# A change to a kernel

A Trainium2 kernel in raw Bass for eight cores. Each change is traced through the code before it is run; then its result is given, and at the end why.

## The inputs

From the reference program:

~~~python
kernel_name = 'mk_seq_postln_d1_jaxref_1024_54949a'
def setup_inputs(seed: int = 0):
    np.random.seed(seed)
    _w = jnp.asarray
    def _L0_attn_setup():
        import jax, jax.numpy as jnp
        import numpy as np
        DT = 1.0
        N_HEAD = 16
        key = jax.random.key(seed)
        ks = jax.random.split(key, 10)
        B, T, D = (2, 2048, 1024)
        s = 1.0 / np.sqrt(D)
        return {'x': jax.random.normal(ks[0], (B, T, D), dtype=jnp.float32), 'Wq': jax.random.uniform(ks[1], (D, D), jnp.float32, -s, s), 'bq': jnp.zeros((D,), jnp.float32), 'Wk': jax.random.uniform(ks[2], (D, D), jnp.float32, -s, s), 'bk': jnp.zeros((D,), jnp.float32), 'Wv': jax.random.uniform(ks[3], (D, D), jnp.float32, -s, s), 'bv': jnp.zeros((D,), jnp.float32), 'Wo': jax.random.uniform(ks[4], (D, D), jnp.float32, -s, s), 'bo': jnp.zeros((D,), jnp.float32), 'alpha': jnp.float32(0.01)}
    _L0_attn_in = _L0_attn_setup()
    def _L0_ffn_setup():
        import jax, jax.numpy as jnp
        import numpy as np
        BLOCK = 16
        _GRID = jnp.array([0.0, 0.5, 1.0, 1.5, 2.0, 3.0, 4.0, 6.0], dtype=jnp.float32)
        _MID = jnp.array([0.25, 0.75, 1.25, 1.75, 2.5, 3.5, 5.0], dtype=jnp.float32)
        def fp4_quant_dequant(x):
            shape = x.shape
            xb = x.reshape(shape[:-1] + (shape[-1] // BLOCK, BLOCK))
            scale = jnp.max(jnp.abs(xb), axis=-1, keepdims=True) / 6.0
            scale = jnp.maximum(scale, jnp.float32(1e-12))
            xn = xb / scale
            idx = jnp.searchsorted(_MID, jnp.abs(xn))
            q = _GRID[idx] * jnp.sign(xn) * scale
            return q.reshape(shape)
        def fp4_linear(x, w):
            xq = fp4_quant_dequant(x)
            wq = fp4_quant_dequant(w)
            return jnp.einsum('bsk,nk->bsn', xq, wq)
        key = jax.random.key(seed)
        k1, k2, k3, k4 = jax.random.split(key, 4)
        H, I = (1024, 2816)
        x = jax.random.normal(k1, (4, 4096, H), dtype=jnp.float32)
        w_gate = jax.random.normal(k2, (I, H), dtype=jnp.float32) * 0.02
        w_up = jax.random.normal(k3, (I, H), dtype=jnp.float32) * 0.02
        w_down = jax.random.normal(k4, (H, I), dtype=jnp.float32) * 0.02
        return {'x': x, 'w_gate': w_gate, 'w_up': w_up, 'w_down': w_down}
    _L0_ffn_in = _L0_ffn_setup()
    _d = {
        "L0_attn_x": _L0_attn_in["x"],
        "L0_attn_Wq": _L0_attn_in["Wq"],
        "L0_attn_bq": _L0_attn_in["bq"],
        "L0_attn_Wk": _L0_attn_in["Wk"],
        "L0_attn_bk": _L0_attn_in["bk"],
        "L0_attn_Wv": _L0_attn_in["Wv"],
        "L0_attn_bv": _L0_attn_in["bv"],
        "L0_attn_Wo": _L0_attn_in["Wo"],
        "L0_attn_bo": _L0_attn_in["bo"],
        "L0_attn_alpha": _L0_attn_in["alpha"],
        "L0_ffn_w_gate": _L0_ffn_in["w_gate"],
        "L0_ffn_w_up": _L0_ffn_in["w_up"],
        "L0_ffn_w_down": _L0_ffn_in["w_down"],
    }
    _x0 = _d["L0_attn_x"]
    _d["L0_attn_x"] = jax.random.normal(jax.random.fold_in(jax.random.key(seed), 1), (8, 2048, 1024), dtype=_x0.dtype)
    del _x0
    return _d
~~~

## The kernel

This version passes the check below. Parts that the changes do not touch are left out, as marked.

~~~python
import numpy as np
import concourse.bass as bass
import concourse.mybir as mybir
from concourse.bass_utils import run_bass_kernel_spmd
from contextlib import ExitStack
F32 = mybir.dt.float32
BF16 = mybir.dt.bfloat16
U16 = mybir.dt.uint16
AF = mybir.ActivationFunctionType
ALU = mybir.AluOpType
AX = mybir.AxisListType
T = 2048
D = 1024
NP = 8
NTT = T // 128
NCT = D // 128
QC = 512
NQC = T // QC
I_FF = 2816
HF = I_FF // 2
NIT = I_FF // 128
EPS = 1e-5
S_MUL = 2.0 ** 63 / 6.0
S_MIN = 1e-12 * 2.0 ** 63
X_MUL = (1.0 - 2.0 ** -24) * 2.0 ** -63
Q_MUL = 2.0 ** 63
class Sem:
    def __init__(self, nc, es, name):
        self.h = es.enter_context(nc.semaphore(name))
        self.n = 0
class Tok:
    def __init__(self, sem, at, seq):
        self.sem = sem
        self.at = at
        self.seq = seq
        self.val = None
class Prog:
    ENGS = ("tensor", "vector", "scalar", "gpsimd", "sync")
    def __init__(self):
        self.ops = {e: [] for e in self.ENGS}
        self.own = {}
        self.seq = 0
    def op(self, eng, at, fn, waits=(), sem=None, k=1, signal=True):
        self.seq += 1
        if sem is None and signal:
            sem = self.own[eng]
        tok = Tok(sem, at, self.seq) if sem is not None else None
        waits = [t for t in waits if t is not None]
        for t in waits:
            assert (t.at, t.seq) < (at, self.seq), (eng, t.at, at)
        self.ops[eng].append((at, self.seq, fn, waits, sem, k, tok))
        return tok
    def finish(self):
        for eng in self.ENGS:
            self.ops[eng].sort(key=lambda o: (o[0], o[1]))
            for (_, _, _, _, sem, k, tok) in self.ops[eng]:
                if sem is not None:
                    sem.n += k
                    tok.val = sem.n
    def emit(self, eng, e):
        done = {}
        for (_, _, fn, waits, sem, k, _) in self.ops[eng]:
# ... lines 63 to 73 left out
def build_program():
    nc = bass.Bass("TRN2", target_bir_lowering=False)
    dram = lambda n, s, dt=F32, kind="ExternalInput": nc.dram_tensor(n, s, dt, kind=kind).ap()
# ... lines 77 to 101 left out
    with es:
        for e, n in (("tensor", "sT"), ("vector", "sV"), ("scalar", "sA"), ("gpsimd", "sG")):
            p.own[e] = Sem(nc, es, n)
        sem = lambda n: Sem(nc, es, n)
        sems = lambda n, k: [Sem(nc, es, f"{n}{i}") for i in range(k)]
        BASE = 16384
        KB = 1024
        def sb(name, cols, dt, off):
            size = cols * (4 if dt == F32 else 2)
            assert off % 32 == 0 and BASE + off + size <= 229344, (name, off, size)
            return nc.alloc_sbuf_tensor_at(name, [128, cols], dt, offset=BASE + off).ap()
        O_C = 0
        O_X = 17 * KB
        O_AT = O_X + 32 * KB
        O_R1 = O_AT + 32 * KB
        O_R2 = O_R1 + 44 * KB
        O_EV = O_R2 + 48 * KB
        O_QZ = O_EV + 10 * KB
# ... lines 120 to 123 left out
        nhalf = sb("nhalf", 1, F32, O_C + 128)
# ... lines 125 to 134 left out
        VW = NTT * 4 * 144
        Vt = [sb("V0", VW, BF16, O_R1 + 16 * KB), sb("V1", VW, BF16, O_R2)]
        VV = [v.rearrange("p (k n d) -> p k n d", n=4, d=144) for v in Vt]
        KT = [sb("KT0", T, BF16, O_R1 + 34 * KB), sb("KT1", T, BF16, O_R2 + 18 * KB)]
        QR = [[sb(f"Q{i}{n}", QC, BF16, o + n * KB) for n in range(4)]
              for i, o in enumerate((O_R2 + 22 * KB, O_R2 + 26 * KB, O_R1 + 38 * KB))]
        PTR = 5
        PT = [sb(f"PT{i}", 2 * QC, BF16, O_R2 + (30 + 2 * i) * KB) for i in range(PTR)]
        SD = [sb(f"SD{i}", 2 * QC, F32, O_R2 + (40 + 4 * i) * KB) for i in range(2)]
# ... lines 144 to 146 left out
        cD = sb("cD", 8, F32, O_C + 192)
        cR = sb("cR", 8, F32, O_C + 224)
# ... lines 149 to 153 left out
        ring = [sb(f"ring{i}", D, F32, O_X + 4 * KB * i) for i in range(4)]
        wo = sb("wos", NCT * D, BF16, O_X + 16 * KB).rearrange("p (c d) -> p c d", d=D)
        wdT = sb("wdT", NIT * D, BF16, O_X + 20 * KB).rearrange(
            "p (q i d) -> p q i d", i=NIT, d=128)
# ... lines 158 to 160 left out
        O_Z = O_R1 + 88 * KB
# ... lines 162 to 165 left out
        hqT = [sb(f"hqT{i}", I_FF, BF16, O_Z + 26624 + 5632 * i).rearrange(
            "p (i t) -> p i t", t=128) for i in range(2)]
        wrow = [sb(f"wrow{i}", D, F32, O_QZ + 4 * KB * i) for i in range(5)] + ring
        W_SLOT = [5, 6, 7, 8] + [(0, 1, 2, 3, 4, 5)[k % 6] for k in range(NTT - 4)]
        assert O_QZ == O_Z + 14 * KB
        stat2 = sb("stat2", 64, F32, O_C + 3 * KB)
# ... lines 172 to 176 left out
        ps = es.enter_context(nc.psum_tensor("ps", [128, 4096], F32)).ap()
# ... lines 178 to 182 left out
        TE, DV, AC, PO, SP = "tensor", "vector", "scalar", "gpsimd", "sync"
        op = p.op
        def quant_chain(src, xn, o, F, r, s):
            nb = F // 16
            blk = lambda a: a.rearrange("p (b k) -> p b k", k=16)
            bc = lambda a: a.unsqueeze(2).broadcast_to([128, nb, 16])
            r, s = r[:, 0:nb], s[:, 0:nb]
            hi = xn.bitcast(U16)[:, 1::2]
            u = o.bitcast(U16)
            k = F / 1024.0
            return [
                (1.22 * k, lambda e: e.tensor_reduce(
                    out=r, in_=blk(src), axis=AX.X, op=ALU.max, apply_absolute_value=True)),
                (0.22, lambda e: e.tensor_scalar(
                    out=s, in0=r, scalar1=S_MUL, scalar2=S_MIN, op0=ALU.mult, op1=ALU.max)),
                (0.56 * k, lambda e: e.reciprocal(out=r, in_=s)),
                (1.23 * k, lambda e: e.scalar_tensor_tensor(
                    out=blk(xn), in0=blk(src), scalar=X_MUL, in1=bc(r),
                    op0=ALU.mult, op1=ALU.mult)),
                (0.69 * k, lambda e: e.tensor_scalar(
                    out=u, in0=hi, scalar1=32.0, scalar2=None, op0=ALU.add)),
                (0.43 * k, lambda e: e.tensor_scalar(
                    out=u, in0=u, scalar1=0xFFC0, scalar2=None, op0=ALU.bitwise_and)),
                (1.23 * k, lambda e: e.scalar_tensor_tensor(
                    out=blk(o), in0=blk(o), scalar=Q_MUL, in1=bc(s),
                    op0=ALU.mult, op1=ALU.mult)),
            ]
# ... lines 210 to 213 left out
        def load_x(c, a):
            t_x[c] = op(PO, a, lambda e: e.dma_start(
                out=xT[:, c], in_=xT_h[c].rearrange("p (c t) -> p c t", t=QC)),
                sem=d_x[c], k=16)
        def load_qk(hp, a, free):
            s = hp % 2
            for w, h in ((0, wq_h), (1, wk_h)):
                t_w[hp] = op(PO, a, lambda e, w=w, h=h: e.dma_start(
                    out=wqk[s][w], in_=h[hp].rearrange("p (c m) -> p c m", m=128)),
                    [free], sem=d_w[s], k=16)
        def load_v(g, a, free):
            t_v[g] = op(PO, a, lambda e: e.dma_start(
                out=wvs, in_=wv_h[g].rearrange("p (c m) -> p c m", m=512)),
                [free], sem=d_v, k=16)
# ... lines 228 to 266 left out
        t2 = op(DV, -95.5, lambda e: e.scalar_tensor_tensor(
            out=tab, in0=tab, scalar=-1.0, in1=tab, op0=ALU.mult, op1=ALU.max), [t_i])
        t3 = op(AC, -95, lambda e: e.activation(
            out=tab, in_=tab, func=AF.Exp, scale=aneg[:, 0:1]), [t1, t2])
# ... lines 271 to 288 left out
        NU = len(units)
        def at(u, j):
            return 16 * u + j
# ... lines 292 to 297 left out
        BUF = [(j - (j > 7)) % 2 for j in range(16)]
        durs = []
        def dv(a, dur, fn, waits):
            durs.append((a, dur))
            return op(DV, a, fn, waits)
        first_jobs = []
        for c in range(NQC):
# ... lines 305 to 328 left out
        PB, DB = 4, 5
# ... lines 330 to 339 left out
        def put_proj(job, keys, bi=PB):
# ... lines 341 to 398 left out
            if kind == "V" and g == 0 and tt == NTT - 1:
                load_v(1, ke + 0.1, tok)
        def score(u, kt, half, n, q0, q1, out, a, need, signal):
            hp, r0 = units[u][0], 64 * half
            return op(TE, a, lambda e: e.matmul(
                out=out, lhsT=KT[hp % 2][r0:r0 + 64, kt * 128:(kt + 1) * 128],
                rhs=QR[u % 3][n][r0:r0 + 64, q0:q1], start=True, stop=True,
                tile_position=(r0, 0)), need, signal=signal)
        def put_score(u, j, nominal):
# ... lines 408 to 431 left out
            if st[0] == "N":
                order = (1, 0) if j % 4 == 0 else (0, 1)
                for half in order:
                    tk = score(u, st[1], half, n, 0, 512, pt[:, half * 512:half * 512 + 512],
                               k0, need if half == order[0] else [], half == order[1])
            else:
                q0 = 256 if j == 3 else 0
                for i, k in enumerate(st[1:]):
                    for half in range(2):
                        c0 = 512 * half + 256 * i
                        tk = score(u, k, half, n, q0, q0 + 256, pt[:, c0:c0 + 256], k0,
                                   need if i + half == 0 else [], i + half == 2)
            s_tok[(u, j)] = (tk, k0)
            free_at[buf] = 1e9
            if j % 4 == 1:
                n = b // 2
                old = sd_exp[n]
                km = max(k0 + 0.3, old.at + 0.02 if old is not None else -1e9)
                x0 = 128 * (1 - b % 2)
                f = dv(km, 0.69, lambda e: e.tensor_tensor(
                    out=SD[n][:, 512 * (b % 2):512 * (b % 2) + 512].rearrange(
                        "p (h q) -> p h q", h=2),
                    in0=dt.rearrange("p (h q) -> p h q", h=2),
                    in1=toep[:, x0:x0 + 256].unsqueeze(1).broadcast_to([128, 2, 256]),
                    op=ALU.mult), [tok, t_tab, old, t_bo if u == 0 else None])
                bfree[DB] = ([f], km)
                s_tok[(u, 8 * n + 7)] = (f, km)
            slot_last[hp] = tk
            q_last[u] = tk
# ... lines 461 to 465 left out
        ex_last = [-50.0]
        av_at = [-50.0]
        def put_exp(u, j):
            hp, qc = units[u]
            st = steps[u][j]
            exp_put.add((u, j))
            tok, a0 = s_tok[(u, j)]
            k0 = max(ex_last[0] + 0.02, at(u, j) + 1.0, a0 + 0.05)
            ri = pt_n[0] % PTR
            pt_n[0] += 1
            if pt_free[ri] is not None:
                k0 = max(k0, pt_free[ri].at + 0.02)
            ex_last[0] = k0
            need = [tok, pt_free[ri], t_tab]
            if st[0] == "D":
                f = op(AC, k0, lambda e: e.activation(
                    out=PT[ri], in_=SD[j // 8], func=AF.Exp), need)
                sd_exp[j // 8] = f
            else:
                src = sc_ps[BUF[j]]
                if st[0] == "N":
                    m = 4 * qc - st[1] - 1 if st[1] < 4 * qc else st[1] - 4 * qc - 4
                    scl = (sclB if st[1] < 4 * qc else sclA)[:, m:m + 1]
                    f = op(AC, k0, lambda e: e.activation(
                        out=PT[ri], in_=src, func=AF.Exp, scale=scl), need)
                else:
                    for i in range(2):
                        m = 1 - i if j == 3 else i
                        scl = (sclB if j == 3 else sclA)[:, m:m + 1]
                        part = lambda t, i=i: t.rearrange("p (h q) -> p h q", h=2)[
                            :, :, 256 * i:256 * i + 256]
                        f = op(AC, k0, lambda e, scl=scl, part=part: e.activation(
                            out=part(PT[ri]), in_=part(src), func=AF.Exp, scale=scl),
                            need if i == 0 else [], signal=i == 1)
                free_tok[BUF[j]], free_at[BUF[j]] = [f], k0
            g = hp // 4
            first, last = j == 0, j == 15
            need = [f] + [v_tok[(g, k)] for k in st[1:]] + [t_one if u == 0 and first else None]
            ka = max([k0 + (1.5 if first else 0.5), av_at[0] + 0.02]
                     + [t.at + 0.02 for t in need if t is not None])
            if first and u > 0:
                need = need + evac[u - 1]
                ka = max([ka] + [t.at + 0.02 for t in evac[u - 1]])
            if st[0] == "N":
                prods = [(h, st[1], 512 * h, 0, 512) for h in range(2)]
            else:
                q0 = 256 if j in (3, 15) else 0
                prods = [(h, k, 512 * h + 256 * i if st[0] == "F" else 256 * h + 512 * i, q0, 256)
                         for i, k in enumerate(st[1:]) for h in range(2)]
            for i, (h, k, c0, q0, w) in enumerate(prods):
                tok = op(TE, ka, lambda e, h=h, k=k, c0=c0, q0=q0, w=w: e.matmul(
                    out=ps_ab[h][:, q0:q0 + w], lhsT=VV[g][:, k, hp % 4, 8 * h:8 * h + 128],
                    rhs=PT[ri][:, c0:c0 + w], start=first, stop=j > 12,
                    skip_group_check=True), need if i == 0 else [], signal=i == len(prods) - 1)
            av_at[0] = ka
            pt_free[ri] = tok
            av_last[hp] = tok
            if last:
                put_norm(u, ka, tok)
        d_n1 = sem("dN1")
        d_n2 = sem("dN2")
        d_n3 = sem("dN3")
        d_n4 = sem("dN4")
        recip = [None]
        def put_norm(u, ka, av):
            hp, qc = units[u]
            s = u % 2
            ev = []
            for half in range(2):
                ev.append(dv(ka + 0.1 + 0.01 * half, 0.68, lambda e, half=half: e.tensor_copy(
                    out=AVs[s][half], in_=ps_ab[half]), [av, norm.get(u - 2)]))
            evac[u] = ev
            for half, row in enumerate((64, 56)):
                t1 = op(PO, ka + 0.5, lambda e, half=half, row=row: e.dma_start(
                    out=den_d[s:s + 1, half * QC:(half + 1) * QC],
                    in_=AVs[s][half][row:row + 1, :]), ev, sem=d_n1, k=16)
            t2 = op(PO, ka + 0.6, lambda e: e.dma_start(
                out=cD, in_=den_d[s].rearrange("(p j) -> p j", j=8)), [t1, recip[0]],
                sem=d_n2, k=16)
            t3 = dv(ka + 5.5, 0.15, lambda e: e.reciprocal(out=cR, in_=cD), [t2, rec_st[0]])
            recip[0] = t3
            t4 = op(PO, ka + 5.6, lambda e: e.dma_start(
                out=rec_d[s].rearrange("(p j) -> p j", j=8), in_=cR), [t3], sem=d_n3, k=16)
            rec_st[0] = t4
            for half in range(2):
                t5 = op(PO, ka + 5.7, lambda e, half=half: e.dma_start(
                    out=recD[64 * half:64 * half + 64, :],
                    in_=rec_d[s:s + 1, half * QC:(half + 1) * QC].broadcast_to([64, QC])),
                    [t4, norm.get(u - 1)], sem=d_n4, k=16)
            km = ka + 14.0 if u < NU - 1 else ka + 14.0 + 9.0
            for half in range(2):
                lo = slice(64 * half, 64 * half + 64)
                norm[u] = dv(km + 0.1 * half, 0.68, lambda e, half=half, lo=lo: e.tensor_tensor(
                    out=attnT[lo, hp, qc * QC:(qc + 1) * QC], in0=AVs[s][half][lo, :],
                    in1=recD[lo, :], op=ALU.mult), [t5])
        rec_st = [None]
        for i, job in enumerate(first_jobs):
            put_proj(job, [-48.0 + 2.0 * i] * 8, bi=(4, 5, 0, 1, 2, 3)[i % 6])
        for i in range(2):
            free_tok[i] = bfree[2 * i][0] + bfree[2 * i + 1][0]
            free_at[i] = max(bfree[2 * i][1], bfree[2 * i + 1][1])
        exps = [(u, j) for u in range(NU) for j in range(16)]
        xi = 0
        def drain(cond):
            nonlocal xi
            while cond():
                put_exp(*exps[xi])
                xi += 1
        seq = []
        for u in range(NU):
            for j in range(16):
                if steps[u][j][0] != "D":
                    seq.append((at(u, j) - 0.98, "S", u, j))
            n = len(jobs[u])
            for i, job in enumerate(jobs[u]):
                b_ = at(u, 4 * (i * 4 // n) + 0.6)
                seq.append((b_, "P", job, [b_ + x for x in (0, 0, 0, 1, 1, 1, 2, 2)]))
        seq.sort(key=lambda t: t[0])
        for nominal, kind, a_, b_ in seq:
            if kind == "P":
                put_proj(a_, b_)
            else:
                drain(lambda: free_at[BUF[b_]] > 1e8
                      or a_ > 0 and b_ % 4 == 0 and (a_ - 1, 8 * (b_ // 8) + 7) not in exp_put)
                put_score(a_, b_, nominal)
        drain(lambda: xi < len(exps))
        A_END = ex_last[0] + 4.0
        t_attn = [norm[u] for u in range(NU - 4, NU)]
        wg_r = wg_h.rearrange("(n q) c -> n q c", q=128)
        wu_r = wu_h.rearrange("(n q) c -> n q c", q=128)
        wd_r = wd_h.rearrange("(n q) i -> n q i", q=128)
        chunks = []
        for n in range(NIT):
            chunks.append((wg_r[n], wgs_d[n], D))
            chunks.append((wu_r[n], wus_d[n], D))
        for n in range(8):
            for h in range(2):
                chunks.append((wd_r[n, :, h * HF:(h + 1) * HF],
                               wds_d[n, :, h * HF:(h + 1) * HF], HF))
        d_wl = sems("dWL", 2)
        d_wt = sems("dWT", 2)
        d_ws = sems("dWS", 2)
        U_US, P_US = 1.27, 0.95
        t_of = lambda a: a * U_US if a > 0 else a * P_US
        k_of = lambda t: t / U_US if t > 0 else t / P_US
        durs.sort()
        def fill_gaps(slack):
            t, i, out, ka = t_of(-18.0), 0, [], -18.0
            while i < len(durs) and durs[i][0] <= ka:
                i += 1
            for _, _, F in chunks:
                for d, _ in quant_chain(wst[0][:, 0:F], wst[0][:, 0:F], wqo[0][:, 0:F], F, qr, qs):
                    while i < len(durs) and t + d > t_of(durs[i][0]) + slack:
                        t = max(t, t_of(durs[i][0])) + durs[i][1]
                        ka = durs[i][0]
                        i += 1
                    nk = durs[i][0] if i < len(durs) else 1e9
                    ka = max(ka + 1e-5, min(k_of(t), nk - 0.005))
                    out.append((ka, k_of(t)))
                    t += d
            return out, k_of(t)
        for slack in (0.2, 0.4, 0.6, 0.8, 1.0, 1.5, 2.0, 3.0, 5.0, 8.0):
            places, q_end = fill_gaps(slack)
# ... lines 629 to 634 left out
        def w_load(k, a):
            src, _, F = chunks[k]
            loads[k] = op(SP, a, lambda e: e.dma_start(out=wst[k % 2][:, 0:F], in_=src),
                          [w_read.get(k - 2), t_x[3] if k < 2 else None],
                          sem=d_wl[k % 2], k=16)
        w_load(0, -40.0)
        w_load(1, -39.9)
        prev = None
        for k, (src, dst, F) in enumerate(chunks):
            s = k % 2
            x = wst[s][:, 0:F]
            o = wqo[s][:, 0:F]
            for n, (dur, fn) in enumerate(quant_chain(x, x, o, F, qr, qs)):
                need = [prev]
                if n == 0:
                    need.append(loads[k])
                if n == 4:
                    need.append(w_tr.get(k - 2))
                prev = op(DV, nxt[0], fn, need)
                nxt = next(places, (nxt[0] + 1e-5, q_end))
                cur = nxt[0]
                if n == 4:
                    w_read[k] = prev
                    if k + 2 < len(chunks):
                        w_load(k + 2, cur)
            t3 = wtr[s][:, 0:F].rearrange("p (c i) -> p c i", i=128)
            w_tr[k] = op(SP, cur + 0.1, lambda e, t3=t3, o=o: e.dma_start_transpose(
                out=t3, in_=o), [prev, w_st.get(k - 2)], sem=d_wt[s], k=16)
            w_st[k] = op(SP, cur + 5.0, lambda e, dst=dst, s=s, F=F: e.dma_start(
                out=dst, in_=wtr[s][:, 0:F]), [w_tr[k]], sem=d_ws[s], k=16)
        W_DONE = cur + 5.0
        t_ws = [w_st[len(chunks) - 2], w_st[len(chunks) - 1]]
        t_wgu = [w_st[2 * NIT - 2], w_st[2 * NIT - 1]]
        assert W_DONE < A_END, (W_DONE, A_END, slack)
        X0 = A_END + 10.0
        SLOT = 0.222
        gate = t_attn + [prev] + t_ws + [av_last[NP - 1]]
        pe_gate = list(free_tok[0]) + list(free_tok[1])
        started = set()
        def fop(eng, a, fn, waits=(), sem=None, k=1, signal=True):
            waits = list(waits)
            if eng not in started:
                started.add(eng)
                waits += gate if eng == SP else pe_gate
            return op(eng, a, fn, waits, sem=sem, k=k, signal=signal)
        d_wo = sem("dWO")
        t_pj = proj_last["all"]
        t_wo = op(PO, at(30, 9), lambda e: e.dma_start(
            out=wo, in_=wo_h.rearrange("p (c d) -> p c d", d=D)), [t_pj], sem=d_wo, k=16)
        SEG = [(0, 4), (4, 4), (8, 3), (11, 4), (15, 4), (19, 3)]
        d_wg = sems("dWG", 6)
        d_wu = sems("dWU", 6)
        t_wg, t_wu = {}, {}
        wgs_r = wgs_d.rearrange("n p x -> p n x")
        wus_r = wus_d.rearrange("n p x -> p n x")
        flat = lambda a: a.rearrange("p n c i -> p n (c i)")
        for c, (n0, nn) in enumerate(SEG):
            a, was = ((at(30, 1), [t_pj]), (at(24, 5), [v_tok[(1, NTT - 1)]]),
                      (at(25, 5), [av_last[3]]), (at(26, 5), [av_last[3]]),
                      (at(28, 9), [av_last[3], slot_last[6]]),
                      (at(30, 5), [slot_last[6], q_last[29]]))[c]
            t_wg[c] = op(SP, a, lambda e, n0=n0, nn=nn: e.dma_start(
                out=flat(wgT[:, n0:n0 + nn]), in_=wgs_r[:, n0:n0 + nn, :]),
                was + t_wgu, sem=d_wg[c], k=16)
        d_rl = sems("dRL", 4)
        d_rs = sems("dRS", 4)
        d_wl2 = sems("dYL", 9)
        d_ws2 = sems("dYS", 9)
        d_xt = sems("dXT", 2)
        d_ht = [sems("dHTa", 2), sems("dHTb", 2)]
        d_wdl = sems("dWDL", 2)
        x_r = x_h.rearrange("(t p) d -> t p d", p=128)
        x1_r = x1_d.rearrange("(t p) d -> t p d", p=128)
        out_r = out_h.rearrange("(t p) d -> t p d", p=128)
        dve = [X0]
        queue = []
        fchain = [prev]
        class Chain:
            def __init__(self, ready, ops, done):
                self.ready = ready
                self.ops = ops
                self.toks = []
                self.done = done
                self.end = None
            def step(self):
                dur, fn, extra = self.ops[len(self.toks)]
                a = max(dve[0], self.ready)
                tk = fop(DV, a, fn, [self.toks[-1] if self.toks else fchain[0]] + extra())
                fchain[0] = tk
                self.toks.append(tk)
                dve[0] = a + dur
                if len(self.toks) == len(self.ops):
                    self.end = dve[0]
                    queue.remove(self)
                    self.done(tk, dve[0])
        def fill(until):
            while queue:
                c = queue[0]
                a = max(dve[0], c.ready)
                if a + c.ops[len(c.toks)][0] * 0.5 > until:
                    return
                c.step()
        def urgent(t, dur, fn, waits):
            fill(t)
            a = max([t, dve[0]] + [w.at + 0.001 for w in waits if w is not None])
            tk = fop(DV, a, fn, waits)
            dve[0] = a + dur
            return tk, a + dur
        def force(c, n):
            while len(c.toks) < n:
                queue[0].step()
        junk_tok = [None]
        ln_n = [0]
        def layer_norm(x, t, tk):
            st = 8 * (ln_n[0] % 8)
            ln_n[0] += 1
            c = lambda i: stat[:, st + i:st + i + 1]
            a1 = fop(AC, t, lambda e: e.activation(
                out=junk, in_=x, func=AF.Identity, accum_out=c(0)), [tk, junk_tok[0]])
            a2 = fop(AC, t + 0.01, lambda e: e.activation(
                out=junk, in_=x, func=AF.Square, accum_out=c(1)), [a1])
            junk_tok[0] = a2
            t += 2.2
            ts = lambda o, i, m, b_: (lambda e: e.tensor_scalar(
                out=c(o), in0=c(i), scalar1=m, scalar2=b_, op0=ALU.mult, op1=ALU.add))
            tt = lambda o, i, j, f: (lambda e: e.tensor_tensor(
                out=c(o), in0=c(i), in1=j, op=f))
            g1 = fop(PO, t, ts(2, 0, -1.0 / D, 0.0), [a2])
            g2 = fop(PO, t, ts(3, 1, 1.0 / D, EPS), [g1])
            g3 = fop(PO, t, tt(4, 2, c(2), ALU.mult), [g2])
            g4 = fop(PO, t, tt(5, 3, c(4), ALU.subtract), [g3])
            g5 = fop(PO, t, tt(6, 5, nhalf, ALU.pow), [g4])
            g6 = fop(PO, t, tt(7, 2, c(6), ALU.mult), [g5])
            n = fop(AC, t + 2.4, lambda e: e.activation(
                out=x, in_=x, func=AF.Identity, scale=c(6), bias=c(7)), [g6])
            return n, t + 3.7
        ln_w = [0]
        ln_done = [None] * 4
# ... lines 773 to 793 left out
        y_free = [(None, 0.0), (None, 0.0)]
        y_n = [0]
        pe = [X0]
        w_free = {i: None for i in range(9)}
        x1_st = {}
        w_last = [None]
        def job_w(tt):
            s = W_SLOT[tt]
            row = wrow[s]
            if tt < 4:
                a = at(30, 1)
                ld = op(SP, a, lambda e: e.dma_start(out=row, in_=x_r[tt]),
                        [t_pj], sem=d_wl2[s], k=16)
            else:
                a = max(X0 - 8.0, pe[0] - 12.0,
                        w_free[s].at + 0.01 if w_free[s] else 0.0)
                ld = op(SP, a, lambda e: e.dma_start(out=row, in_=x_r[tt]),
                        [w_free[s]] if w_free[s] else [prev] + t_ws, sem=d_wl2[s], k=16)
            y = y_n[0] % 2
            y_n[0] += 1
            t0 = max(pe[0], y_free[y][1] + 0.01, a + 0.1)
            ya = ps_y[y]
            need = [t_wo, y_free[y][0], norm[NU - 4 + tt // 4], t_bo]
            for c in range(2):
                fop(TE, t0, lambda e, c=c: e.matmul(
                    out=ya[:, c * 512:(c + 1) * 512], lhsT=one33[0:33, :],
                    rhs=bo33[0:33, c * 512:(c + 1) * 512], start=True, stop=False),
                    need if c == 0 else [], signal=False)
            for i in range(NCT):
                for c in range(2):
                    last = i == NCT - 1 and c == 1
                    tk = fop(TE, t0, lambda e, i=i, c=c: e.matmul(
                        out=ya[:, c * 512:(c + 1) * 512],
                        lhsT=attnT[:, i, tt * 128:(tt + 1) * 128],
                        rhs=wo[:, i, c * 512:(c + 1) * 512],
                        start=False, stop=(i == NCT - 1)), [], signal=last)
            pe[0] = t0 + 18 * SLOT
            w_last[0] = tk
            rt, t = urgent(pe[0] + 0.05, 1.25, lambda e: e.tensor_tensor(
                out=row, in0=ya, in1=row, op=ALU.add), [tk, ld])
            y_free[y] = (rt, t)
            nt, t = layer_norm_w(row, rt)
            sv = fop(PO, t + 0.1, lambda e: e.dma_start(out=x1_r[tt], in_=row),
                     [nt], sem=d_ws2[s], k=16)
            x1_st[tt] = (sv, t + 3.5)
            w_free[s] = sv
        ring_n = [0]
        ring_user = [None, None, None]
        def take_ring():
            s = ring_n[0] % 3
            ring_n[0] += 1
            old = ring_user[s]
            if old is None:
                return s, w_free[6 + s]
            if isinstance(old, Chain):
                force(old, 5)
                return s, old.toks[4]
            return s, old
        x1_chain = {}
        x1q_tr = {}
        xt_last = {}
        xt_at = {}
        def start_x1(tt, t):
            s, fr_ = take_ring()
            row = ring[1 + s]
            sv, ts = x1_st[tt]
            a = max(t, ts - 2.0, fr_.at + 0.01, sv.at + 0.01)
            ld = fop(SP, a, lambda e: e.dma_start(out=row, in_=x1_r[tt]),
                     [fr_, sv], sem=d_rl[s], k=16)
            q = tt % 2
            if tt >= 2:
                force(x1_chain[tt - 2], 7)
            def done_(tok, t_):
                b_ = max([t_ + 0.05] + ([xt_last[tt - 2].at + 0.01] if tt >= 2 else []))
                x1q_tr[tt] = fop(SP, b_, lambda e: e.dma_start_transpose(
                    out=x1qT[q], in_=x1q[q]), [tok, xt_last.get(tt - 2)],
                    sem=d_xt[q], k=16)
                xt_at[tt] = b_ + 6.0
            ch = quant_chain(row, row, x1q[q], D, fr, fs)
            ex = [lambda: [ld], lambda: [], lambda: [], lambda: [],
                  lambda: [x1q_tr.get(tt - 2)], lambda: [], lambda: []]
            c = Chain(max(a, ts) + 5.0, [(d, f, x) for (d, f), x in zip(ch, ex)], done_)
            queue.append(c)
            x1_chain[tt] = c
            ring_user[s] = c
        g_n = [0]
        h_n = [0]
        h_chain = [None, None, None]
        silu_tok, mul_tok = {}, {}
        hq_tr = {}
        hq_at = {}
        hcs = {}
        d_last = {}
        def segment(tt, ci, xt):
            n0, nn = SEG[ci]
            n_ = g_n[0]
            g_n[0] += 1
            g = n_ % 2
            F = nn * 128
            half = ci // 3
            c0 = (n0 - 11 * half) * 128
            if ci % 3 == 0:
                h_n[0] += 1
                if h_chain[(h_n[0] - 1) % 3] is not None:
                    force(h_chain[(h_n[0] - 1) % 3], 5)
            hs = (h_n[0] - 1) % 3
            t0 = pe[0]
            for k_, (wT, pst, tw) in enumerate(((wgT, ps_g, t_wg), (wuT, ps_u, t_wu))):
                for i in range(NCT):
                    need = []
                    if i == 0:
                        need = [xt, tw[ci], silu_tok.get(n_ - 2) if k_ == 0
                                else mul_tok.get(n_ - 2)]
                        t0 = max([t0] + [w.at + 0.001 for w in need if w is not None])
                    last = i == NCT - 1
                    tk = fop(TE, t0, lambda e, i=i, wT=wT, pst=pst: e.matmul(
                        out=pst[g][:, 0:F], lhsT=x1qT[tt % 2][:, i, :],
                        rhs=wT[:, n0:n0 + nn, i, :], start=(i == 0),
                        stop=(i == NCT - 1)), need, signal=last)
                if k_ == 0:
                    tg = tk
                t0 += 8 * SLOT * F / 512
            pe[0] = t0
            mo = mul_tok.get(n_ - 2)
            si = fop(AC, max(t0 - 8 * SLOT * F / 512 + 0.05, mo.at + 0.01 if mo else 0),
                     lambda e: e.activation(
                out=sg[g][:, 0:F], in_=ps_g[g][:, 0:F], func=AF.Silu), [tg, mo])
            silu_tok[n_] = si
            ch_ = h_chain[hs]
            old = [ch_.toks[4]] if ch_ is not None else gate + list(w_free.values())
            mu, t = urgent(t0 + 0.05, 0.68 * F / 512, lambda e: e.tensor_tensor(
                out=hb[hs][:, c0:c0 + F], in0=sg[g][:, 0:F], in1=ps_u[g][:, 0:F],
                op=ALU.mult), [tk, si] + old)
            mul_tok[n_] = mu
            if ci % 3 == 2:
                idx = 2 * tt + half
                q = idx % 2
                def done_(tok, t_):
                    fr_ = d_last.get(tt - 2)
                    b_ = max(t_ + 0.05, fr_.at + 0.01 if fr_ else 0.0)
                    hq_tr[idx] = fop(SP, b_, lambda e: e.dma_start_transpose(
                        out=hqT[tt % 2][:, 11 * half:11 * half + 11, :], in_=hq[q]),
                        [tok, fr_], sem=d_ht[half][tt % 2], k=16)
                    hq_at[idx] = b_ + 8.0
                cc = quant_chain(hb[hs], hb[hs], hq[q], HF, fr, fs)
                ex = [lambda: [mu], lambda: [], lambda: [], lambda: [],
                      lambda: [hq_tr.get(idx - 2)], lambda: [], lambda: []]
                c = Chain(t, [(d, f, x) for (d, f), x in zip(cc, ex)], done_)
                queue.append(c)
                h_chain[hs] = c
                hcs[idx] = c
            return tk
        def job_g(tt):
            force(x1_chain[tt], 7)
            if tt >= 2:
                force(hcs[2 * tt - 3], 7)
            pe[0] = max(pe[0], xt_at[tt])
            for ci in range(6):
                tk = segment(tt, ci, x1q_tr[tt])
            xt_last[tt] = tk
        t_wd = []
        out_last = {}
        def job_d(tt):
            force(hcs[2 * tt + 1], 7)
            pe[0] = max(pe[0], hq_at[2 * tt + 1])
            s, fr_ = take_ring()
            row = ring[1 + s]
            a = max(pe[0] - 6.0, fr_.at + 0.01)
            ld = fop(SP, a, lambda e: e.dma_start(out=row, in_=x1_r[tt]),
                     [fr_, x1_st[tt][0]], sem=d_rl[s], k=16)
            y = y_n[0] % 2
            y_n[0] += 1
            ya = ps_y[y]
            t0 = max(pe[0], y_free[y][1] + 0.01, a + 0.1)
            for it in range(NIT):
                for c in range(2):
                    last = it == NIT - 1 and c == 1
                    tk = fop(TE, t0, lambda e, it=it, c=c: e.matmul(
                        out=ya[:, c * 512:(c + 1) * 512], lhsT=hqT[tt % 2][:, it, :],
                        rhs=wdT[:, 4 * c:4 * c + 4, it, :],
                        start=(it == 0), stop=(it == NIT - 1)),
                        [hq_tr[2 * tt], hq_tr[2 * tt + 1], y_free[y][0]] + t_wd
                        if it == 0 and c == 0 else [], signal=last)
            pe[0] = t0 + 44 * SLOT
            d_last[tt] = tk
            rt, t = urgent(pe[0] + 0.05, 1.25, lambda e: e.tensor_tensor(
                out=row, in0=ya, in1=row, op=ALU.add), [tk, ld])
            y_free[y] = (rt, t)
            nt, t = layer_norm(row, t + 0.05, rt)
            sv = fop(PO, t + 0.1, lambda e: e.dma_start(out=out_r[tt], in_=row),
                     [nt], sem=d_rs[s], k=16)
            ring_user[s] = sv
            out_last[s] = sv
        for tt in range(NTT):
            job_w(tt)
            if tt >= 9 and tt % 2 or tt == 14:
                c = (9, 11, 13, 14, 15).index(tt)
                for c in ((c,), (c, c + 1))[tt == 15]:
                    n0, nn = SEG[c]
                    t_wu[c] = fop(SP, pe[0] - 2.0 + 0.1 * c, lambda e, n0=n0, nn=nn: e.dma_start(
                        out=flat(wuT[:, n0:n0 + nn]), in_=wus_r[:, n0:n0 + nn, :]),
                        gate, sem=d_wu[c], k=16)
            if tt == 4:
                start_x1(0, pe[0])
            if tt == 6:
                start_x1(1, pe[0])
        wd_s = wds_d.rearrange("q p x -> p q x")
        for h in range(2):
            t_wd.append(fop(SP, pe[0] + 0.2, lambda e, h=h: e.dma_start(
                out=wdT[:, 4 * h:4 * h + 4].rearrange("p q i d -> p q (i d)"),
                in_=wd_s[:, 4 * h:4 * h + 4, :]), [w_last[0]], sem=d_wdl[h], k=16))
        LAG = 1
        for tt in range(NTT + LAG):
            if tt < NTT:
                job_g(tt)
                if tt + 2 < NTT:
                    start_x1(tt + 2, pe[0] - 10.0)
            if tt >= LAG:
                job_d(tt - LAG)
        END = pe[0] + 100.0
        for r in sorted(out_last):
            op(SP, END, lambda e, r=r: e.wait_ge(d_rs[r].h, d_rs[r].n), [], signal=False)
        p.finish()
        with nc.Block() as block:
            @block.tensor
            def _(e):
                p.emit("tensor", e)
            @block.vector
            def _(e):
                p.emit("vector", e)
            @block.scalar
            def _(e):
                p.emit("scalar", e)
            @block.gpsimd
            def _(e):
                p.emit("gpsimd", e)
            @block.sync
            def _(e):
                p.emit("sync", e)
    return nc
def kernel(L0_attn_x, L0_attn_Wq, L0_attn_bq, L0_attn_Wk, L0_attn_bk,
           L0_attn_Wv, L0_attn_bv, L0_attn_Wo, L0_attn_bo, L0_attn_alpha,
# ... lines 1036 to 1038 left out
    B = x.shape[0]
    def pairs(w):
        return f32(np.asarray(w).T.reshape(NCT, 128, NP, 128).transpose(2, 1, 0, 3)
                   .reshape(NP, 128, NCT * 128))
    ins = {
# ... lines 1044 to 1050 left out
        "bv_b": f32(np.tile(np.asarray(L0_attn_bv).reshape(1, D), (128, 1))),
        "bo_b": f32(np.asarray(L0_attn_bo).reshape(1, D)),
        "alpha_b": f32(np.tile(np.asarray(L0_attn_alpha).reshape(1, 1), (128, 1))),
# ... lines 1054 to 1056 left out
    in_maps = [dict(ins, x=f32(x[b]),
                    xT=f32(x[b].T.reshape(NCT, 128, NQC, QC).transpose(2, 1, 0, 3)
                           .reshape(NQC, 128, NCT * QC))) for b in range(B)]
    res = run_bass_kernel_spmd(nc, in_maps, core_ids=list(range(B)))
    out = np.stack([res.results[b]["out"] for b in range(B)], axis=0)
    return out.astype(np.float32)
~~~

## The check

Each version is built for the chip and then run in the instruction-level simulator with its race detector on. The run must end, and the outputs must be finite and agree with the reference within bounds. A version can fail by a data race, a semaphore race, a deadlock, NaN or inf, wrong values, a read of memory that it has not written, or a refusal by the build. The simulator fills memory that was never written with NaN and refuses most reads of bytes that still belong to an earlier tile.

## Change 1, to the kernel above

~~~diff
--- before.py
+++ after.py
@@ -501,7 +501,7 @@
             g = hp // 4
             first, last = j == 0, j == 15
             need = [f] + [v_tok[(g, k)] for k in st[1:]] + [t_one if u == 0 and first else None]
-            ka = max([k0 + (1.5 if first else 0.5), av_at[0] + 0.02]
+            ka = max([k0 + (2.6 if first else 0.5), av_at[0] + 0.02]
                      + [t.at + 0.02 for t in need if t is not None])
             if first and u > 0:
                 need = need + evac[u - 1]
@@ -542,17 +542,18 @@
             t2 = op(PO, ka + 0.6, lambda e: e.dma_start(
                 out=cD, in_=den_d[s].rearrange("(p j) -> p j", j=8)), [t1, recip[0]],
                 sem=d_n2, k=16)
-            t3 = dv(ka + 5.5, 0.15, lambda e: e.reciprocal(out=cR, in_=cD), [t2, rec_st[0]])
+            kr = ka + 8.0 if u < NU - 1 else ka + 19.0
+            t3 = dv(kr, 0.15, lambda e: e.reciprocal(out=cR, in_=cD), [t2, rec_st[0]])
             recip[0] = t3
-            t4 = op(PO, ka + 5.6, lambda e: e.dma_start(
+            t4 = op(PO, kr + 0.1, lambda e: e.dma_start(
                 out=rec_d[s].rearrange("(p j) -> p j", j=8), in_=cR), [t3], sem=d_n3, k=16)
             rec_st[0] = t4
             for half in range(2):
-                t5 = op(PO, ka + 5.7, lambda e, half=half: e.dma_start(
+                t5 = op(PO, kr + 0.2, lambda e, half=half: e.dma_start(
                     out=recD[64 * half:64 * half + 64, :],
                     in_=rec_d[s:s + 1, half * QC:(half + 1) * QC].broadcast_to([64, QC])),
                     [t4, norm.get(u - 1)], sem=d_n4, k=16)
-            km = ka + 14.0 if u < NU - 1 else ka + 14.0 + 9.0
+            km = ka + 18.0 if u < NU - 1 else ka + 33.0
             for half in range(2):
                 lo = slice(64 * half, 64 * half + 64)
                 norm[u] = dv(km + 0.1 * half, 0.68, lambda e, half=half, lo=lo: e.tensor_tensor(
@@ -701,6 +702,7 @@
         d_wl2 = sems("dYL", 9)
         d_ws2 = sems("dYS", 9)
         d_xt = sems("dXT", 2)
+        d_fin = sems("dFin", 2)
         d_ht = [sems("dHTa", 2), sems("dHTb", 2)]
         d_wdl = sems("dWDL", 2)
         x_r = x_h.rearrange("(t p) d -> t p d", p=128)
@@ -876,6 +878,9 @@
             queue.append(c)
             x1_chain[tt] = c
             ring_user[s] = c
+        HB_WAS = ((), (0,), (0, 1))
+        HQ_WAS = ((1, 2), (2,))
+        HQT_WAS = ((2, 3), (3, 4))
         g_n = [0]
         h_n = [0]
         h_chain = [None, None, None]
@@ -920,7 +925,7 @@
                 out=sg[g][:, 0:F], in_=ps_g[g][:, 0:F], func=AF.Silu), [tg, mo])
             silu_tok[n_] = si
             ch_ = h_chain[hs]
-            old = [ch_.toks[4]] if ch_ is not None else gate + list(w_free.values())
+            old = [ch_.toks[4]] if ch_ is not None else gate + [w_free[i] for i in HB_WAS[hs]]
             mu, t = urgent(t0 + 0.05, 0.68 * F / 512, lambda e: e.tensor_tensor(
                 out=hb[hs][:, c0:c0 + F], in0=sg[g][:, 0:F], in1=ps_u[g][:, 0:F],
                 op=ALU.mult), [tk, si] + old)
@@ -931,13 +936,16 @@
                 def done_(tok, t_):
                     fr_ = d_last.get(tt - 2)
                     b_ = max(t_ + 0.05, fr_.at + 0.01 if fr_ else 0.0)
+                    was = [w_free[i] for i in HQT_WAS[tt % 2]] if tt < 2 else []
                     hq_tr[idx] = fop(SP, b_, lambda e: e.dma_start_transpose(
                         out=hqT[tt % 2][:, 11 * half:11 * half + 11, :], in_=hq[q]),
-                        [tok, fr_], sem=d_ht[half][tt % 2], k=16)
+                        [tok, fr_] + was, sem=d_ht[half][tt % 2], k=16)
                     hq_at[idx] = b_ + 8.0
                 cc = quant_chain(hb[hs], hb[hs], hq[q], HF, fr, fs)
                 ex = [lambda: [mu], lambda: [], lambda: [], lambda: [],
-                      lambda: [hq_tr.get(idx - 2)], lambda: [], lambda: []]
+                      lambda: [hq_tr.get(idx - 2)] + (
+                          [w_free[i] for i in HQ_WAS[q]] if idx < 2 else []),
+                      lambda: [], lambda: []]
                 c = Chain(t, [(d, f, x) for (d, f), x in zip(cc, ex)], done_)
                 queue.append(c)
                 h_chain[hs] = c
@@ -965,17 +973,29 @@
             y_n[0] += 1
             ya = ps_y[y]
             t0 = max(pe[0], y_free[y][1] + 0.01, a + 0.1)
-            for it in range(NIT):
-                for c in range(2):
-                    last = it == NIT - 1 and c == 1
-                    tk = fop(TE, t0, lambda e, it=it, c=c: e.matmul(
-                        out=ya[:, c * 512:(c + 1) * 512], lhsT=hqT[tt % 2][:, it, :],
-                        rhs=wdT[:, 4 * c:4 * c + 4, it, :],
-                        start=(it == 0), stop=(it == NIT - 1)),
-                        [hq_tr[2 * tt], hq_tr[2 * tt + 1], y_free[y][0]] + t_wd
-                        if it == 0 and c == 0 else [], signal=last)
+            final = tt == NTT - 1
+            order = [(it, c) for it in range(NIT) for c in range(2)]
+            if final:
+                order = [(it, c) for c in range(2) for it in range(NIT)]
+            tks = []
+            for it, c in order:
+                need = []
+                if (it, c) == (0, 0):
+                    need = [hq_tr[2 * tt], y_free[y][0]] + t_wd
+                elif (it, c) == (NIT // 2, 0):
+                    need = [hq_tr[2 * tt + 1]]
+                last = it == NIT - 1 and (c == 1 or final)
+                tk = fop(TE, t0, lambda e, it=it, c=c: e.matmul(
+                    out=ya[:, c * 512:(c + 1) * 512], lhsT=hqT[tt % 2][:, it, :],
+                    rhs=wdT[:, 4 * c:4 * c + 4, it, :],
+                    start=(it == 0), stop=(it == NIT - 1)), need, signal=last)
+                if last:
+                    tks.append(tk)
             pe[0] = t0 + 44 * SLOT
             d_last[tt] = tk
+            if final:
+                last_rows(row, ya, tks, ld, t0)
+                return
             rt, t = urgent(pe[0] + 0.05, 1.25, lambda e: e.tensor_tensor(
                 out=row, in0=ya, in1=row, op=ALU.add), [tk, ld])
             y_free[y] = (rt, t)
@@ -984,6 +1004,34 @@
                      [nt], sem=d_rs[s], k=16)
             ring_user[s] = sv
             out_last[s] = sv
+        def last_rows(row, ya, tks, ld, t0):
+            hv = lambda a, h: a[:, 512 * h:512 * h + 512]
+            c = lambda i, j=1: stat2[:, i:i + j]
+            st = []
+            for h in range(2):
+                rt, t = urgent(t0 + 22 * SLOT * (h + 1), 0.63, lambda e, h=h: e.tensor_tensor(
+                    out=hv(row, h), in0=hv(ya, h), in1=hv(row, h), op=ALU.add), [tks[h], ld])
+                tk, t = urgent(t, 0.75, lambda e, h=h: e.bn_stats(
+                    out=c(6 * h, 6), in_=hv(row, h)), [rt])
+                st.append(tk)
+            tk, t = urgent(t, 0.21, lambda e: e.bn_aggr(out=c(12, 2), in_=c(0, 12)), st)
+            tk, t = urgent(t, 0.15, lambda e: e.tensor_scalar(
+                out=c(0), in0=c(12), scalar1=-1.0, scalar2=None, op0=ALU.mult), [tk])
+            tk, t = urgent(t, 0.15, lambda e: e.tensor_scalar(
+                out=c(1), in0=c(13), scalar1=EPS, scalar2=None, op0=ALU.add), [tk])
+            tk = fop(PO, t + 0.05, lambda e: e.tensor_tensor(
+                out=c(14), in0=c(1), in1=nhalf, op=ALU.pow), [tk])
+            tk = fop(PO, t + 0.06, lambda e: e.tensor_tensor(
+                out=c(15), in0=c(0), in1=c(14), op=ALU.mult), [tk])
+            t += 1.0
+            n0 = fop(AC, t + 0.05, lambda e: e.activation(
+                out=hv(row, 0), in_=hv(row, 0), func=AF.Identity, scale=c(14), bias=c(15)), [tk])
+            n1, _ = urgent(t + 0.05, 0.6, lambda e: e.tensor_scalar(
+                out=hv(row, 1), in0=hv(row, 1), scalar1=c(14), scalar2=c(15),
+                op0=ALU.mult, op1=ALU.add), [tk])
+            for h, n in enumerate((n0, n1)):
+                fop((PO, SP)[h], t + 1.0, lambda e, h=h: e.dma_start(
+                    out=hv(out_r[NTT - 1], h), in_=hv(row, h)), [n], sem=d_fin[h], k=16)
         for tt in range(NTT):
             job_w(tt)
             if tt >= 9 and tt % 2 or tt == 14:
@@ -1013,6 +1061,8 @@
         END = pe[0] + 100.0
         for r in sorted(out_last):
             op(SP, END, lambda e, r=r: e.wait_ge(d_rs[r].h, d_rs[r].n), [], signal=False)
+        for f in d_fin:
+            op(SP, END, lambda e, f=f: e.wait_ge(f.h, f.n), [], signal=False)
         p.finish()
         with nc.Block() as block:
             @block.tensor
~~~

### Trace

1. The diff, in order.
- `put_exp`: the first AV position becomes `k0 + 2.6`.
- `put_norm`: the reciprocal, `rec_d` write and `recD` load move to `kr` = ka+8 (ka+19 for the last unit). `km` becomes ka+18 (last ka+33).
- `d_fin`: two new semaphores.
- `HB_WAS`, `HQ_WAS`, `HQT_WAS`: new tables of wrow slots.
- `segment`: the first use of each `hb` waits on `gate` plus listed slots, not all nine.
- `done_` and `ex`: listed waits for the first `hqT` and `hq` writes.
- `job_d`: waits split over it=0 and it=11. The final tile runs column half by column half.
- `last_rows`: a DVE/Pool/ACT tail on `stat2`, with two stores.
- The end waits on `d_fin`.

2. Attention recycling. Can unit u+1 overwrite `recD` before norm u reads it? `[t4, norm.get(u - 1)]` holds its load, and norm u sits at ka+18.1, below the next unit's load near ka+24.2. `AVs[s]` is rewritten by unit u+2, whose copy has `[av, norm.get(u - 2)]`. `den_d[s]` follows that copy. `cD` is held by `recip[0]` and `cR` by `rec_st[0]`. `rec_d[s]` is rewritten only after norm u, which waited on `t5`. Closed.

3. Semaphores d_n1 to d_n4. Each next increment comes after the earlier wait: `t2` waits on `t1` on the same Pool queue, the next `t2` waits on `recip`, and the next `t3` (hence the next `t4`) waits on `rec_st`. Two halves share d_n1, but the wait is for their total. No early pass arises.

4. Does the `op` assertion refuse the last norm? It sits at ka+33.1, about ex_last+33.6. The gate enters SP through `start_x1(0, pe[0])` after five W jobs, where pe is at least ex_last + 4 + 10 + 5*18*0.222 = ex_last+33.98. `job_w(12)` needs it at about ex_last+62. Both lie after it. Lines 629 to 634 are left out, so the `W_DONE` placement cannot be recomputed; nothing printed contradicts it.

5. `job_d` waits. In both orders (0,0) is first and carries `hq_tr[2*tt]`, `y_free` and `t_wd`. The first read of `hqT[:, 11]` is (11,0), which carries `hq_tr[2*tt+1]`. In the final order the c=1 pass comes after all of c=0. Closed by `elif (it, c) == (NIT // 2, 0)`.

6. Final tile. `tks` holds two tokens, at (21,0) and (21,1). The DVE add of half 0 reads 512 fp32 columns, one 2 KiB bank, while the PE writes the next bank; the Trainium skill's PSUM page makes collisions a matter of bank and quadrant. `bn_stats` writes stat2 0..5 and 6..11, and `bn_aggr` writes 12..13 after both through `st` and the DVE waits. c(0) and c(1) are then rewritten after aggregation, and c(14), c(15) by Pool in chained order. ACT normalises half 0 and DVE half 1, on disjoint bytes, both after `tk`. Each store waits on its own half, and the waits on `f.n` cover both. Earlier `stat2` users in `layer_norm_w` are left out, but `ld` waits on `x1_st[15]`, which follows the last such normalisation. Closed.

7. Now the narrowed recycling waits. The removed text was `list(w_free.values())`, which made the first `hb` write, and everything after it, follow the last stores out of all nine rows. Which bytes does each row hold? From O_Z, with `assert O_QZ == O_Z + 14 * KB`:
- wrow0 14336..18432
- wrow1 18432..22528
- wrow2 22528..26624
- wrow3 26624..30720
- wrow4 30720..34816

8. `hqT[0]` starts at O_Z+26624 and is 2816*2 = 5632 bytes, so it spans 26624..32256: wrow3 and wrow4. `hqT[1]` spans 32256..37888: wrow4. The table says `((2, 3), (3, 4))`. Index 1 includes 4 and is sufficient; index 0 omits 4.

9. Do the halves touch the missing row? Half 0 of tile 0 writes 11*128*2 = 2816 bytes, 26624..29440: wrow3 only, and listed. Half 1 writes 29440..32256. Its bytes 30720..32256 lie in wrow4, which is not listed.

10. Who last uses wrow4? `W_SLOT` from tt=4 cycles 0..5, so slot 4 serves tt=8 and tt=14. The final access is tt=14's store, `in_=row` on Pool, token `w_free[4]` on `d_ws2[4]`. It reads all of wrow4.

11. Does something else order that store before `hq_tr[1]`?
- `hq_tr[1]` waits on its chain token, `fr_` = `d_last.get(-2)` = None, and slots 2 and 3 (the tt=12 and tt=13 stores).
- The chain for idx 1 waits on `mu`, `hq_tr.get(-1)` = None and HQ_WAS[1] = slot 2.
- The `hb` waits add slots 0 and 1, that is tt=10 and tt=11.
- `gate` holds attention and weight tokens only.
- Ring loads at this stage take `w_free[6]` to `w_free[8]` and the `x1_st` of low tiles. Among the ring loads, `x1_st[14]` is first awaited by `start_x1(14)`, after `job_g(12)`.
- The tt=14 reload of slot 4 waited on the tt=8 store, an older value.

PE passing `job_w(15)` proves at most that the tt=13 sum was read from PSUM, not that the tt=14 store has landed. `layer_norm_w` is left out, but it is called before `sv` exists for its own tile. For tt=15 it receives only `row` and `rt`, and no printed line passes it the tt=14 store.

12. Could queue order help? The store is on Pool and the transpose on SP, and the DMA page of the Trainium skill says DMAs are ordered only by the completion semaphore. Even completion in issue order on Pool would not help, since the newest store awaited is tt=13's, issued before tt=14's. So the read of wrow4 and the transposing write to `hqT[0]` half 1 are unordered, whatever the distance in time.

13. The other tables. The addresses of `hb` and `hq` are in left-out lines, so their entries cannot be proved. `hqT[1]` is covered by slot 4, but its writes come after `hq_tr[1]` on SP and cannot order it.

14. Weighing. The attention retiming, split waits and tail close. The open pair is the tt=14 store reading wrow4 against `hq_tr[1]` writing 30720..32256. Real time between them is probably long enough for values to stay right, so the forecast is that the race detector reports a data race rather than wrong numbers. A hang or a build refusal has no support in the printed lines.

Verdict before the run: it fails with a data race (chance of passing: 6 in 100).

### Result

The version failed with a data race.

~~~text
RaceCondition: Single-core race (core 0)
WRITE(hqT0_113) without proper synchronization with prior op READ(wrow4_119) that updates dYS4 to 32, but this WRITE only waited on dYS4 >= 16. Both are SDMA packets (numbered per (queue, engine) ring, over the whole run, in the order their producers registered them): prior is packets on SWDGE queue 0 (qPoolDynamic) engines 0,1,2,3,4,5,6,7,8,9,10,11,12,13,14,15 (#229 on engine 0); current is packets on HWDGE queue of SP (qSPDynamicHW) engines 0,1,2,3,4,5,6,7,8,9,10,11,12,13,14,15 (#223 on engine 0): different DMA queues, and nothing but a waited semaphore orders packets across queues. Remedy:  [cut]
Prior Instruction I-12257 :  PL DMACopy out=[dt.float32@x1_scr_set+1835008:[[1024, 128], [1, 1024]]] in=[dt.float32@wrow4_119_set:[[1024, 128], [1, 1024]]] queue=qPoolDynamic mode=Copy oob_is_err=True cce_op=AluOpType.bypass single_packet=False ant_dge_precooked=False  update:S[dYS4]+=16
Current Instruction I-12968 :  SP DmaTransposeAnt out=[dt.bfloat16@hqT0_113_set+1408:[[2816, 128], [128, 11], [1, 128]]] in=[dt.bfloat16@hq1_112_set:[[1408, 128], [1, 1408]]] tile_src_rows=16 tile_src_cols=128  update:S[dHTb0]+=16
~~~

## Trying a fix

Steps 8 to 11 found it: WRITE(hqT0_113) at element offset 1408 is `hq_tr[1]`, and READ(wrow4_119) is the tt=14 store that takes dYS4 to 32. Only dYS4 >= 16 was waited on. `HQT_WAS[0]` has to include slot 4.

~~~diff
--- before.py
+++ after.py
@@ -881,5 +881,5 @@
         HB_WAS = ((), (0,), (0, 1))
         HQ_WAS = ((1, 2), (2,))
-        HQT_WAS = ((2, 3), (3, 4))
+        HQT_WAS = ((2, 3, 4), (3, 4))
         g_n = [0]
         h_n = [0]
~~~

Both transposes into `hqT[0]` now wait for the last store of wrow4 (dYS4 >= 32), so `was` covers every row under that buffer. The store is placed during the W jobs, before these transposes, so the position assertion and deadlock look unlikely to bite. The remaining risk is a second fault hidden behind the first: the `hb` and `hq` addresses are left out, and `last_rows` comes later in the run. The listed entries fit a likely contiguous layout. Chance of passing: 86 in 100.

The patched version passed the check.

The pass confirms that one missing slot in `HQT_WAS` caused the race, and that no second fault stood behind it in the check; the patched version was not run on a chip. The patch cures the fault. It orders one transpose more than it must: half 0 of tile 0 touches no byte of wrow4, yet its transpose waits too.

## Why change 1 failed

The deciding rule is in the message and on the Trainium skill's DMA page: with no drain or barrier between them, as here, only a waited completion semaphore orders two DMAs on different queues. Before the change, `gate + list(w_free.values())` included slot 4, and that order ran on through `mu`, the chain and the transpose. A chip has the same hazard: tile 14 of x1 could be stored with overwritten bytes (not run).

The trace in hindsight. The forecast of the trace was right, and steps 8 to 11 decided it. One detail of step 11 is wrong without changing its result: idx 1 uses `hb[1]`, whose wait `HB_WAS[1]` adds slot 0 only, and slot 1 is listed for `hb[2]`; neither entry has slot 4. Step 6 on `stat2` users and step 11 on `layer_norm_w` rested partly on left-out lines, and step 13 left the `hb` and `hq` entries unproved. The patched version passing with those entries unchanged settles them for the checker, along with step 4's placement doubt. Step 14's remark that real time "is probably long enough for values to stay right" was a guess that no run shows.

To carry over. When a blanket wait is narrowed to a table of reused slots, compute the byte range of each new buffer against every old slot, half by half, and check that each overlapped slot's last access, not an earlier one on the same semaphore, is ordered before the new write, by a direct wait or through a chain of waits.
